# A change to a kernel

A Trainium2 kernel in raw Bass for eight cores. Each change is traced through the code before it is run; then its result is given, and at the end why.

## The inputs

From the reference program:

~~~python
kernel_name = 'mk_prb_d1_jaxref_2048_5a4065'
def setup_inputs(seed: int = 0):
    np.random.seed(seed)
    _w = jnp.asarray
    def _L0_attn_setup():
        import jax, jax.numpy as jnp
        import numpy as np
        NUM_HEADS = 16
        LN_EPS = 1e-05
        def _rope(x):
            S, D = (x.shape[-2], x.shape[-1])
            rot = D // 2
            inv_freq = 1.0 / 10000.0 ** (jnp.arange(0, rot, 2, dtype=jnp.float32) / rot)
            ang = jnp.arange(S, dtype=jnp.float32)[:, None] * inv_freq[None, :]
            ang = jnp.repeat(ang, 2, axis=-1)
            cos, sin = (jnp.cos(ang), jnp.sin(ang))
            xr, xp = (x[..., :rot], x[..., rot:])
            x1, x2 = (xr[..., 0::2], xr[..., 1::2])
            rot_half = jnp.stack((-x2, x1), axis=-1).reshape(xr.shape)
            xr = xr * cos + rot_half * sin
            return jnp.concatenate([xr, xp], axis=-1)
        key = jax.random.key(seed)
        k1, k2, k3 = jax.random.split(key, 3)
        B, S, D = (4, 2048, 2048)
        X = jax.random.normal(k1, (B, S, D), dtype=jnp.float32)
        ln_w = jnp.ones((D,), dtype=jnp.float32)
        ln_b = jnp.zeros((D,), dtype=jnp.float32)
        W_in = jax.random.normal(k2, (D, 3 * D), dtype=jnp.float32) * 0.02
        W_out = jax.random.normal(k3, (D, D), dtype=jnp.float32) * 0.02
        return {'X': X, 'ln_w': ln_w, 'ln_b': ln_b, 'W_in': W_in, 'W_out': W_out}
    _L0_attn_in = _L0_attn_setup()
    def _L0_ffn_setup():
        import jax, jax.numpy as jnp
        import numpy as np
        ZERO_POINT = 128.0
        def _dequant(wq, scale):
            return (wq.astype(jnp.float32) - ZERO_POINT) * scale[:, None]
        key = jax.random.key(seed)
        ks = jax.random.split(key, 7)
        H, I = (2048, 8192)
        B, S = (2, 2048)
        hidden_state = jax.random.normal(ks[0], (B, S, H), dtype=jnp.float32)
        gate_w = jax.random.randint(ks[1], (I, H), 0, 256, dtype=jnp.int32)
        up_w = jax.random.randint(ks[2], (I, H), 0, 256, dtype=jnp.int32)
        down_w = jax.random.randint(ks[3], (H, I), 0, 256, dtype=jnp.int32)
        gate_scale = jax.random.uniform(ks[4], (I,), dtype=jnp.float32) * 0.02
        up_scale = jax.random.uniform(ks[5], (I,), dtype=jnp.float32) * 0.02
        down_scale = jax.random.uniform(ks[6], (H,), dtype=jnp.float32) * 0.02
        return {'hidden_state': hidden_state, 'gate_w': gate_w, 'gate_scale': gate_scale, 'up_w': up_w, 'up_scale': up_scale, 'down_w': down_w, 'down_scale': down_scale}
    _L0_ffn_in = _L0_ffn_setup()
    _d = {
        "L0_attn_X": _L0_attn_in["X"],
        "L0_attn_ln_w": _L0_attn_in["ln_w"],
        "L0_attn_ln_b": _L0_attn_in["ln_b"],
        "L0_attn_W_in": _L0_attn_in["W_in"],
        "L0_attn_W_out": _L0_attn_in["W_out"],
        "L0_ffn_gate_w": _L0_ffn_in["gate_w"],
        "L0_ffn_gate_scale": _L0_ffn_in["gate_scale"],
        "L0_ffn_up_w": _L0_ffn_in["up_w"],
        "L0_ffn_up_scale": _L0_ffn_in["up_scale"],
        "L0_ffn_down_w": _L0_ffn_in["down_w"],
        "L0_ffn_down_scale": _L0_ffn_in["down_scale"],
    }
    _x0 = _d["L0_attn_X"]
    _d["L0_attn_X"] = jax.random.normal(jax.random.fold_in(jax.random.key(seed), 1), (4, 2048, 2048), dtype=_x0.dtype)
    del _x0
    return _d
~~~

## The kernel

This version passes the check below. Parts that the changes do not touch are left out, as marked.

~~~python
import math
from contextlib import ExitStack
import numpy as np
import ml_dtypes
import concourse.bass as bass
import concourse.mybir as mybir
from concourse.bass_utils import run_bass_kernel_spmd
F32 = mybir.dt.float32
BF16 = mybir.dt.bfloat16
AF = mybir.ActivationFunctionType
ALU = mybir.AluOpType
AX = mybir.AxisListType
BF = ml_dtypes.bfloat16
B, S, D, NH, DH, II = 4, 2048, 2048, 16, 128, 8192
ND = D // 128
NT = S // 128
NTO = 8
NI = II // 128
SCALE = 1.0 / math.sqrt(DH)
EPS = 1e-5
INV_D = 1.0 / D
def tiles_of(p):
    if p:
        return ([(k + x, t) for k, n in (("Q", 2), ("K", 4)) for t in range(n) for x in "RP"]
                + [("V", t) for t in range(16)])
    out = []
    for t in range(4):
        if t < 2:
            out += [("QR", t), ("QP", t)]
        out += [("KR", t), ("KP", t)] + [("V", 4 * t + i) for i in range(4)]
    return out
TILES = [tiles_of(p) for p in range(8)]
PLACE = [{t: i for i, t in enumerate(ts)} for ts in TILES]
TURNS = [[t for t in ts if t[0][1:] == "R"] for ts in TILES]
SQUARES = [("Q", 0, 0), ("Q", 1, 0), ("K", 0, 0), ("K", 1, 0), ("K", 0, 1), ("K", 1, 1)]
SQUARE_STEP = [20, 29, 39, 43, 47, 52]
NORM_STEP = [25, 28, 31, 35, 41, 42, 45, 46, 50, 51, 55, 58]
NORM_TURN = [False] * 4 + [True, False] * 3 + [True, True]
DEN_STEP = [5] * 7 + [7]
def plan_of(p):
    work = []
    for i, (kind, t) in enumerate(TILES[p]):
        work += [(0.5 if kind == "V" else 1.0, ("mm", i, c)) for c in range(ND)]
        if kind[1:] == "P":
# ... lines 45 to 52 left out
PLAN = [None] + [plan_of(p) for p in range(1, 8)]
EARLY = [0, 1, 2, 4, 5, 7]
FILL = [[] for _ in range(64)]
for _i in range(len(EARLY) * 14):
    FILL[24 + _i * 40 // (len(EARLY) * 14)].append((_i // 14, _i % 14))
LATE = [8, 9] + EARLY + [3, 6] + list(range(10, 32))
BATCHES = [[0], [1], [2], [3], [4, 5, 6, 7], [8, 9, 10, 11], [12, 13, 14, 15]]
class Program:
    def __init__(self, nc, st):
        self.nc = nc
        d = {}
        def din(name, shape, dtype):
            d[name] = nc.dram_tensor(name, shape, dtype, kind="ExternalInput").ap()
        din("xb", [S, D], F32)
        din("wip", [24, 128, 4096], F32)
        din("wop", [4, 128, 8192], F32)
        din("gbp", [32, 128, 4096], BF16)
        din("ubp", [32, 128, 4096], BF16)
# ... lines 71 to 80 left out
        d["out"] = nc.dram_tensor("out", [NTO * 128, D], F32, kind="ExternalOutput").ap()
        d["xns"] = nc.dram_tensor("xns", [128, ND, 1024], BF16, kind="Internal").ap()
        d["ctxs"] = nc.dram_tensor("ctxs", [NH, 128, 1024], BF16, kind="Internal").ap()
        self.d = d
        def at(name, shape, dtype, offset):
            return nc.alloc_sbuf_tensor_at(name, shape, dtype, offset=offset)
# ... lines 87 to 113 left out
        self.qm = at("qm", [128, 2], F32, c + 5632)
        self.km = at("km", [128, 2], F32, c + 5664)
        self.biasc = [at(f"biasc{i}", [128, 2], F32, c + 5696 + 32 * i) for i in range(2)]
        a = 22272
        self.xn2 = [at(f"xn2_{k}", [128, ND * 512], BF16, a + 16384 * k) for k in range(4)]
        self.cos = at("cos_sb", [128, S], F32, 87808)
        self.sin = at("sin_sb", [128, S], F32, 96000)
        self.k2 = [at(f"k2_{i}", [128, 2 * S], BF16, 104192 + 8192 * i) for i in range(2)]
        self.q2 = [at(f"q2_{i}", [128, 2 * 1024], BF16, 120576 + 4096 * i) for i in range(2)]
        self.v2 = [at(f"v2_{i}", [128, NT * 256], BF16, 128768 + 8192 * i) for i in range(2)]
        self.wbf = [at(f"wbf{i}", [128, 4096], BF16, 145152 + 8192 * i) for i in range(3)]
        self.wf32 = [at(f"wf32_{i}", [128, 512], F32, 169728 + 2048 * i) for i in range(4)]
        self.ebig = at("ebig", [128, 16 * 512], BF16, 177920)
        self.tsum = at("tsum", [128, 2048], F32, 194304)
        self.es = [at(f"es{i}", [128, 512], F32, 202496 + 2048 * i) for i in range(2)]
        self.rb = at("rb", [128, 512], F32, 206592)
        self.rraw = [at(f"rraw{i}", [128, 512], BF16, 208640 + 1024 * i) for i in range(2)]
        self.ra = [at(f"ra{i}", [128, 512], F32, 210688 + 2048 * i) for i in range(2)]
        self.rs = at("rs", [128, 512], F32, 214784)
        self.sqb = at("sqb", [128, 1024], BF16, 216832)
        self.ctx = [at(f"ctx{i}", [128, 2 * 1024], BF16, 218880 + 4096 * i) for i in range(2)]
        xt_at = [a + 32768, a + 40960, a + 49152, a + 57344, 177920, 186112, 194304, 112384,
                 a + 49152, a + 57344, 177920, 186112, 194304, 112384, 136960, 218880]
        self.xt = [at(f"xt{t}", [128, D], F32, o) for t, o in enumerate(xt_at)]
        self.xnst = [at("xnst0", [128, 8, 512], BF16, 136960), at("xnst1", [128, 8, 512], BF16, 218880)]
        self.bt = [at(f"bt{i}", [128, 128], F32, 202496 + 512 * i) for i in range(4)]
        self.ri = at("ri", [128, 512], F32, 206592)
        self.ctxf = at("ctxf", [128, NH * 1024], BF16, a)
        self.wob = [at(f"wob{i}", [128, 8192], BF16, a + 32768 + 16384 * i) for i in range(2)]
        self.wof = [[at(f"wof{w}{i}", [128, 512], F32, o + 2048 * i) for i in range(4)]
                    for w, o in enumerate((208640, 218880))]
        self.acc = at("out_acc", [128, NTO * D], F32, 87808)
        self.hfm = at("hfm", [128, NI * 512], BF16, a)
        self.xnfm = at("xnfm", [128, ND * 1024], BF16, 153344)
        self.wstage = at("wstage", [128, 16384], BF16, 186112)
        self.sgp = at("sgp", [128, 512], F32, 218880)
        self.sup = at("sup", [128, 512], F32, 220928)
        self.dsc = [at(f"dsc{i}", [128, 512], F32, 222976 + 2048 * i) for i in range(2)]
        ws = self.wstage
        self.gb2 = [ws[:, p * 4096:(p + 1) * 4096] for p in range(2)]
        self.ub2 = [ws[:, 8192 + p * 4096:8192 + (p + 1) * 4096] for p in range(2)]
        self.dw2 = [ws[:, q * 8192:(q + 1) * 8192] for q in range(2)]
        self.bank = [nc.alloc_psum_tensor(f"bank{i}", [128, 512], F32) for i in range(8)]
# ... lines 157 to 166 left out
        sem = lambda name: st.enter_context(nc.semaphore(name))
# ... lines 168 to 176 left out
        self.s_r2 = sem("s_r2")
        self.s_sc = sem("s_sc")
        self.s_xha = sem("s_xha")
        self.s_xhp = sem("s_xhp")
        self.s_bt = sem("s_bt")
        self.s_bT = sem("s_bT")
        self.s_ri = sem("s_ri")
        self.s_tr = sem("s_tr")
        self.s_te = sem("s_te")
        self.s_tn = sem("s_tn")
        self.s_xd = [sem(f"s_xd{i}") for i in range(2)]
        self.s_wl = [sem(f"s_wl{i}") for i in range(4)]
        self.s_wc = sem("s_wc")
        self.s_pj = sem("s_pj")
        self.s_ev = sem("s_ev")
        self.s_tu = sem("s_tu")
        self.s_ta = sem("s_ta")
        self.s_ts = sem("s_ts")
        self.s_ro = sem("s_ro")
        self.s_sq = sem("s_sq")
        self.s_nm = sem("s_nm")
        self.s_nr = sem("s_nr")
        self.s_bi = sem("s_bi")
        self.s_ms = sem("s_ms")
        self.s_ex = sem("s_ex")
        self.s_av = sem("s_av")
        self.s_sm = sem("s_sm")
        self.s_es = sem("s_es")
        self.s_dn = sem("s_dn")
        self.s_rc = sem("s_rc")
        self.s_cx = sem("s_cx")
        self.s_cd = [sem(f"s_cd{i}") for i in range(2)]
        self.s_cl = sem("s_cl")
        self.s_wol = [sem(f"s_wol{i}") for i in range(4)]
        self.s_woc = sem("s_woc")
        self.s_po = sem("s_po")
        self.s_poe = sem("s_poe")
        self.s_pf = sem("s_pf")
        self.s_pp = sem("s_pp")
        self.s_poa = sem("s_poa")
        self.s_xl = sem("s_xl")
        self.s_ds = [sem(f"s_ds{i}") for i in range(2)]
        self.s_r1p = sem("s_r1p")
        self.s_lg = [sem(f"s_lg{i}") for i in range(2)]
        self.s_lu = [sem(f"s_lu{i}") for i in range(2)]
        self.s_ld = [sem(f"s_ld{i}") for i in range(2)]
# ... lines 223 to 239 left out
    def evicted(self, p, tile):
        return 28 * p + PLACE[p][tile] + 1
    def turned(self, p, tile):
        return 6 * p + TURNS[p].index(tile) + 1
    def sync(self, e):
        d = self.d
        self.load_x(e, 0)
        for i, (name, dst) in enumerate([("lnwc", self.lnw), ("lnbc", self.lnb), ("idf", self.idf)]):
            e.dma_start(out=dst[:, :], in_=d[name][:, :]).then_inc(self.s_const[i], 16)
        for t in (1, 2, 3):
            self.load_x(e, t)
        self.load_w(e, 0)
        for i, (name, dst) in enumerate([("pmat", self.pm), ("cosp", self.cos), ("sinp", self.sin)]):
            e.dma_start(out=dst[:, :], in_=d[name][:, :]).then_inc(self.s_const[3 + i], 16)
        self.load_w(e, 1)
        for t in (4, 5, 6, 7):
            self.load_x(e, t)
        self.load_w(e, 2)
        e.wait_ge(self.s_tr, 16)
        for t in (8, 9):
            self.load_x(e, t)
        self.spill_x(e, 0)
        e.wait_ge(self.s_tr, 32)
        for t in (10, 11, 12, 13):
            self.load_x(e, t)
        self.spill_x(e, 1)
        e.wait_ge(self.s_xd[0], 32)
        self.load_x(e, 14)
        e.wait_ge(self.s_xd[1], 32)
        self.load_x(e, 15)
        self.load_w(e, 3)
        self.load_w(e, 4)
        for i, (name, dst) in enumerate([("gscp", self.gsc), ("uscp", self.usc)]):
            e.dma_start(out=dst[:, :], in_=d[name][:, :]).then_inc(self.s_const[6 + i], 16)
        for g in range(7):
            self.load_w(e, 3 * (g + 1) + 2)
            if g:
                self.spill_ctx(e, 2 * g - 1)
            if g < 6:
                self.load_w(e, 3 * (g + 2))
            self.spill_ctx(e, 2 * g)
            if g < 6:
                self.load_w(e, 3 * (g + 2) + 1)
        e.wait_ge(self.s_ro, 6 * 8)
        e.wait_ge(self.s_pj, 28 * 8)
        for n in range(8):
            self.load_wo(e, n)
        for q in range(2):
            e.wait_ge(self.s_cd[q], 16 * 6)
        for h in range(12):
            self.load_ctx(e, h)
        self.spill_ctx(e, 13)
        for n in range(8, 16):
            self.load_wo(e, n)
        for q in range(2):
            e.wait_ge(self.s_cd[q], 16 * 7)
            self.load_ctx(e, 12 + q)
        for n in range(16, 32):
            self.load_wo(e, n)
        e.wait_ge(self.s_cx, 32)
        for q in range(2):
            e.dma_start(out=self.xnfm[:, q * 8192:(q + 1) * 8192], in_=d["xns"][:, 8 * q:8 * q + 8, :]
                        ).then_inc(self.s_xl, 16)
        for n in range(32, 48):
            self.load_wo(e, n)
        for i in range(2):
            self.load_gu(e, 0, i)
        for n in range(48, 64):
            self.load_wo(e, n)
        e.wait_ge(self.s_woc, 64)
        for tg in range(2):
            for fg in range(2):
                if tg:
                    e.wait_ge(self.s_tv, 12 + 4 * fg)
                self.load_ds(e, tg, fg)
            for i in range(32):
                if tg or i >= 2:
                    self.load_gu(e, tg, i)
            for m in range(16):
                par = m % 2
                if m < 2:
                    e.wait_ge(self.s_u, tg * 64 + 64)
                else:
                    e.wait_ge(self.s_dp, tg * 16 + m - 1)
                e.dma_start(out=self.dw2[par], in_=d["dwp"][m, :, :]).then_inc(self.s_ld[par], 16)
                if m in (7, 11):
                    fg = m // 4 + 1
                    e.wait_ge(self.s_tv, tg * 16 + 4 * (fg - 1))
                    self.load_ds(e, tg, fg)
        e.wait_ge(self.s_st, 16 * 32)
    def load_x(self, e, t):
        e.dma_start(out=self.xt[t][:, :], in_=self.d["xb"][t * 128:(t + 1) * 128, :]).then_inc(self.s_ldx[t], 16)
    def load_w(self, e, j):
        for q in range(8):
            n = 8 * j + q
            if n >= 4:
                e.wait_ge(self.s_wc, n - 3)
            e.dma_start(out=self.wf32[n % 4][:, :], in_=self.d["wip"][j, :, q * 512:(q + 1) * 512]
                        ).then_inc(self.s_wl[n % 4], 16)
    def spill_x(self, e, k):
        for q in range(2):
            e.wait_ge(self.s_tn, 16 * k + 8 * q + 8)
            e.dma_start(out=self.d["xns"][:, 8 * q:8 * q + 8, k * 512:(k + 1) * 512], in_=self.xnst[q][:, :, :]
                        ).then_inc(self.s_xd[q], 16)
    def spill_ctx(self, e, h):
        e.wait_ge(self.s_cx, 2 * h + 2)
        e.dma_start(out=self.d["ctxs"][h, :, :], in_=self.ctx[h // 2 % 2][:, (h % 2) * 1024:(h % 2 + 1) * 1024]
                    ).then_inc(self.s_cd[h % 2], 16)
    def load_ctx(self, e, h):
        e.dma_start(out=self.ctxf[:, h * 1024:(h + 1) * 1024], in_=self.d["ctxs"][h, :, :]).then_inc(self.s_cl, 16)
    def load_wo(self, e, n):
        if n >= 4:
            e.wait_ge(self.s_woc, n - 3)
        e.dma_start(out=self.wof[n >= 16][n % 4][:, :], in_=self.d["wop"][n // 16, :, (n % 16) * 512:(n % 16 + 1) * 512]
                    ).then_inc(self.s_wol[n % 4], 16)
    def load_gu(self, e, tg, i):
        n, par = tg * 32 + i, i % 2
        if i < 2:
            if tg:
                e.wait_ge(self.s_dp, tg * 16)
        else:
            e.wait_ge(self.s_u, (n - 2) * 2 + 2)
        e.dma_start(out=self.gb2[par], in_=self.d["gbp"][i, :, :]).then_inc(self.s_lg[par], 16)
        e.dma_start(out=self.ub2[par], in_=self.d["ubp"][i, :, :]).then_inc(self.s_lu[par], 16)
    def load_ds(self, e, tg, fg):
        e.dma_start(out=self.dsc[fg % 2][:, :], in_=self.d["dsp"][fg, :, :]).then_inc(self.s_ds[fg % 2], 16)
    def tensor(self, e):
        self.first_tensor(e)
        self.attn_tensor(e)
        self.out_tensor(e)
        self.ffn_tensor(e)
    def first_tensor(self, e):
        e.wait_ge(self.s_const[2], 16)
        e.wait_ge(self.s_vconst, 4)
        for k in range(4):
# ... lines 375 to 388 left out
                    e.wait_ge(self.s_te, n - 3)
                    if n - 4 < 32:
                        e.wait_ge(self.s_tn, n - 3)
                for i in range(4):
                    m = e.transpose(self.pst[n % 4][:, i * 128:(i + 1) * 128],
                                    self.xt[4 * k + i][:, c * 128:(c + 1) * 128], self.idf[:, :])
                m.then_inc(self.s_tr, 1)
            for i, (kind, t) in enumerate(TILES[0]):
                if (t // 4 if kind == "V" else t) != k:
                    continue
                if i in (0, 2, 4):
                    e.wait_ge(self.s_wc, 4 * i + 8)
                if i == 0 or (kind, t) in (("QR", 1), ("KR", 2), ("KR", 3)):
                    e.wait_ge(self.s_te, 16 * k + 16)
                for c in range(ND):
                    self.proj_tensor(e, 0, i, c)
                if kind[1:] == "P":
                    self.turn_tensor(e, 0, TURNS[0].index((kind[0] + "R", t)))
                if kind == "V" and t in (8, 9, 10, 11):
                    for j in (2 * (t - 8), 2 * (t - 8) + 1):
                        self.norm_tensor(e, 0, j)
        for j in range(8, 12):
            self.norm_tensor(e, 0, j)
    def proj_tensor(self, e, p, i, c):
        kind, t = TILES[p][i]
        n = 28 * p + i
        if c == 0 and n >= 2:
            e.wait_ge(self.s_ev, n - 1)
        if kind == "V":
            m = e.matmul(self.pj[n % 2][:, 0:256],
                         self.xn2[t // 4][:, c * 512 + (t % 4) * 128:c * 512 + (t % 4) * 128 + 128],
                         self.wbf[2][:, c * 256:c * 256 + 256], start=(c == 0), stop=(c == ND - 1))
        else:
            half = 128 if kind[1] == "P" else 0
            m = e.matmul(self.pj[n % 2][:, :],
                         self.wbf[0 if kind[0] == "Q" else 1][:, c * 256 + half:c * 256 + half + 128],
                         self.xn2[t][:, c * 512:c * 512 + 512], start=(c == 0), stop=(c == ND - 1))
        if c == ND - 1:
            m.then_inc(self.s_pj, 1)
    def turn_tensor(self, e, p, r):
        n = 6 * p + r
        e.wait_ge(self.s_ev, self.evicted(p, TURNS[p][r]))
        if p == 0 and r == 0:
            e.wait_ge(self.s_const[3], 16)
        if n:
            e.wait_ge(self.s_ts, n)
        if p and r == 0:
            e.wait_ge(self.s_nr, 12 * p)
        e.matmul(self.ptu[:, :], self.pm[:, :], self.rraw[n % 2][:, :], start=True, stop=True
                 ).then_inc(self.s_tu, 1)
# ... lines 439 to 456 left out
    def nbank(self, p, j):
        return self.ptu if p and NORM_TURN[j] else self.pmi
    def attn_tensor(self, e):
        for n in range(64 * 8):
# ... lines 461 to 467 left out
            else:
                e.wait_ge(self.s_te, 64)
            e.matmul(self.psc[n % 2][:, :], self.k2[g % 2][:, hh * 2048 + kb * 128:hh * 2048 + (kb + 1) * 128],
                     self.q2[g % 2][:, hh * 1024 + qg * 512:hh * 1024 + qg * 512 + 512],
                     start=True, stop=True).then_inc(self.s_ms, 1)
            if g < 7:
                p = g + 1
                for what in PLAN[p][s]:
                    if what[0] == "mm":
                        i, c = what[1:]
                        if c == 0 and TILES[p][i] == ("QR", 0):
                            e.wait_ge(self.s_wc, 24 * p + 8)
                        if c == 0 and TILES[p][i] == ("KR", 0):
                            e.wait_ge(self.s_wc, 24 * p + 16)
                        if c == 0 and TILES[p][i] == ("V", 0):
                            e.wait_ge(self.s_wc, 24 * p + 24)
                        self.proj_tensor(e, p, i, c)
                    elif what[0] == "turn":
                        self.turn_tensor(e, p, what[1])
                    else:
                        self.norm_tensor(e, p, what[1])
            else:
                for k, h in FILL[s]:
                    self.early_tensor(e, k, h)
            if n >= 2:
                self.context_tensor(e, n - 2)
            if kb == DEN_STEP[g] and n >= 16:
                self.den_tensor(e, n // 16 - 1)
        self.context_tensor(e, 510)
        self.context_tensor(e, 511)
    def context_tensor(self, e, m):
        g, u, kb = m // 64, m // 16, m % 16
        hh = m % 64 // 32
        e.wait_ge(self.s_ex, m + 1)
        if m % 64 < 16:
            e.wait_ge(self.s_ev, self.evicted(g, ("V", kb)))
        if kb == 0 and u >= 2:
            e.wait_ge(self.s_cx, u - 1)
        e.matmul(self.pcx[u % 2][:, :], self.v2[g % 2][:, kb * 256 + hh * 128:kb * 256 + (hh + 1) * 128],
                 self.ebig[:, kb * 512:kb * 512 + 512], start=(kb == 0), stop=(kb == 15)).then_inc(self.s_av, 1)
    def den_tensor(self, e, u):
        e.wait_ge(self.s_es, u + 1)
        if u:
            e.wait_ge(self.s_rc, u)
        p = u // 4 + 1
        if u == 0:
            e.wait_ge(self.s_nr, 12)
        elif p < 8 and u % 4 in (1, 2):
            e.wait_ge(self.s_nr, 12 * p + (4 if u % 4 == 1 else 10))
        e.matmul(self.pmi[:, :], self.ones_f[:, :], self.es[u % 2][:, :], start=True, stop=True
                 ).then_inc(self.s_dn, 1)
    def early_tensor(self, e, k, h):
        if h == 0:
            if k == 0:
                e.wait_ge(self.s_ev, 28 * 8)
                e.wait_ge(self.s_cl, 16 * 14)
                e.wait_ge(self.s_woc, 16)
            if k >= 2:
                e.wait_ge(self.s_pp, k - 1)
        tb = EARLY[k]
        m = e.matmul(self.po[k % 2][:, :], self.ctxf[:, h * 1024 + tb * 128:h * 1024 + (tb + 1) * 128],
                     self.wob[0][:, h * 512:(h + 1) * 512], start=(h == 0), stop=(h == 13))
        if h == 13:
            m.then_inc(self.s_pf, 1)
    def out_tensor(self, e):
        e.wait_ge(self.s_woc, 32)
        e.wait_ge(self.s_pp, 5)
        for h in range(14):
            self.outproj(e, 0, h, 0)
        self.den_tensor(e, 31)
        e.wait_ge(self.s_pp, 6)
        for h in range(14):
            self.outproj(e, 1, h, 0)
        e.wait_ge(self.s_cx, 32)
        for i in (0, 1):
            for h in (14, 15):
                self.outproj(e, i, h, 0)
        for i in range(2, 32):
            if i in (16, 24):
                e.wait_ge(self.s_woc, 2 * i + 16)
            if i < 4:
                e.wait_ge(self.s_poe, i - 1)
            elif i < 10:
                e.wait_ge(self.s_poa, i - 3)
            else:
                e.wait_ge(self.s_poe, i - 7)
            first = 14 if i < 8 else 0
            for h in range(first, NH):
                self.outproj(e, i, h, first)
    def outproj(self, e, i, h, first):
        fg, tb = LATE[i] // NTO, LATE[i] % NTO
        m = e.matmul(self.po[i % 2][:, :], self.ctxf[:, h * 1024 + tb * 128:h * 1024 + (tb + 1) * 128],
                     self.wob[fg % 2][:, h * 512:(h + 1) * 512], start=(h == first), stop=(h == NH - 1))
        if h == NH - 1:
            m.then_inc(self.s_po, 1)
    def ffn_tensor(self, e):
        e.wait_ge(self.s_poe, 26)
        for tg in range(2):
            for ic in range(NI):
                isc, i2, sl = ic // 2, ic % 2, ic % 2
                n, par = tg * NI + ic, isc % 2
                for gate in (True, False):
# ... lines 570 to 582 left out
                    m.then_inc(self.s_g if gate else self.s_u, 1)
                    if gate and ic >= 2:
                        self.hsum_tensor(e, tg, ic - 2)
            self.hsum_tensor(e, tg, NI - 2)
            self.hsum_tensor(e, tg, NI - 1)
            for fg in range(4):
                for pc in range(4):
# ... lines 590 to 596 left out
                    for tb in range(4):
                        if pc == 0 and fg:
                            e.wait_ge(self.s_tv, tg * 16 + (fg - 1) * 4 + tb + 1)
                        for i in range(16):
                            m = e.matmul(self.pd[tb][:, :],
                                         self.hfm[:, (pc * 16 + i) * 512 + tb * 128:(pc * 16 + i) * 512 + tb * 128 + 128],
                                         self.dw2[par][:, i * 512:(i + 1) * 512],
                                         start=(pc == 0 and i == 0), stop=False)
                        if tb == 3:
                            m.then_inc(self.s_dp, 1)
# ... lines 607 to 609 left out
    def hsum_tensor(self, e, tg, ic):
        e.wait_ge(self.s_h, tg * NI + ic + 1)
        if ic == 0 and tg:
            e.wait_ge(self.s_he, tg)
        e.matmul(self.phs[:, :], self.ones_bb[:, :], self.hfm[:, ic * 512:(ic + 1) * 512],
                 start=(ic == 0), stop=(ic == NI - 1)).then_inc(self.s_hs, 1)
    def vmark(self, inst):
        inst.then_inc(self.s_vself, 1)
        self.nv += 1
    def vector(self, e):
        for dst, val in ((self.ones_bb, 1.0), (self.ones_f, 1.0), (self.n128, -128.0), (self.eps_c, EPS)):
            e.memset(dst[:, :], val).then_inc(self.s_vconst, 1)
        self.first_vector(e)
        self.attn_vector(e)
        self.ffn_vector(e)
# ... lines 625 to 673 left out
    def rows_vector(self, e, k):
        e.wait_ge(self.s_ri, k + 1)
        for c in range(ND):
            n = 16 * k + c
            if k and c % 8 == 0:
                e.wait_ge(self.s_xd[c // 8], 16)
            e.wait_ge(self.s_te, n + 1)
            e.tensor_mul(self.xnst[c // 8][:, c % 8, :], self.pst[n % 4][:, :], self.ri[:, :]
                         ).then_inc(self.s_tn, 1)
# ... lines 683 to 698 left out
    def norm_vector(self, e, p, j):
        kind, h, half = SQUARES[j // 2]
        o = (0 if kind == "Q" else 2 + 2 * half) + j % 2
        e.wait_ge(self.s_nm, 12 * p + j + 1)
        e.reduce_max(self.mx[:, h, o:o + 1], self.nbank(p, j)[:, :], axis=AX.X).then_inc(self.s_nr, 1)
    def bound_vector(self, e, p):
        e.wait_ge(self.s_nr, 12 * p + 12)
        self.vmark(e.reduce_max(self.qm[:, :], self.mx[:, :, 0:2], axis=AX.X))
        self.vmark(e.reduce_max(self.km[:, :], self.mx[:, :, 2:6], axis=AX.X))
        e.wait_ge(self.s_vself, self.nv)
        self.vmark(e.tensor_add(self.qm[:, :], self.qm[:, :], self.km[:, :]))
        e.wait_ge(self.s_vself, self.nv)
        if p >= 2:
            e.wait_ge(self.s_ex, 64 * (p - 1))
        e.tensor_scalar(self.biasc[p % 2][:, :], self.qm[:, :], -0.5 * SCALE, None, ALU.mult).then_inc(self.s_bi, 1)
    def attn_vector(self, e):
        for n in range(64 * 8):
            g, s, u, kb = n // 64, n % 64, n // 16, n % 16
            if kb == 0 and u:
                self.sum_vector(e, u - 1, 2)
            if kb == DEN_STEP[g] + (g < 7) and u:
                self.scale_vector(e, u - 1)
            if kb == 8:
# ... lines 722 to 734 left out
        for k in range(len(EARLY)):
            e.wait_ge(self.s_po, k + 3)
            a = self.acc[:, EARLY[k] * D:EARLY[k] * D + 512]
            e.tensor_add(a, a, self.po[k % 2][:, :]).then_inc(self.s_poa, 1)
# ... lines 739 to 757 left out
    def scale_vector(self, e, u):
# ... lines 759 to 765 left out
        if g < 7:
            if g >= 2:
                e.wait_ge(self.s_cd[h % 2], 16 * (g - 1))
            dst, o = self.ctx[g % 2], h % 2 * 1024 + qg * 512
        else:
# ... lines 771 to 805 left out
    def amark(self, inst):
        inst.then_inc(self.s_aself, 1)
        self.na += 1
    def scalar(self, e):
        self.first_scalar(e)
        self.attn_scalar(e)
        self.out_scalar(e)
        self.ffn_scalar(e)
    def first_scalar(self, e):
# ... lines 815 to 822 left out
        for k in range(4):
# ... lines 824 to 828 left out
            for c in range(ND):
                n = 16 * k + c
                e.wait_ge(self.s_tr, n + 1)
                e.activation(self.xn2[k][:, c * 512:(c + 1) * 512], self.pst[n % 4][:, :], AF.Identity,
                             bias=self.lnb[:, c:c + 1], scale=self.lnw[:, c:c + 1]).then_inc(self.s_te, 1)
            for i, (kind, t) in enumerate(TILES[0]):
                if (t // 4 if kind == "V" else t) != k:
                    continue
                self.evict_scalar(e, 0, i)
                if kind == "KP" and k < 3:
                    self.stats_scalar(e, 4 + k)
                if kind == "V" and t in (7, 8, 9, 10):
                    self.square_scalar(e, 0, t - 7)
        self.square_scalar(e, 0, 4)
        self.square_scalar(e, 0, 5)
    def stats_scalar(self, e, b):
        ts = BATCHES[b]
        lo, hi = ts[0], ts[-1] + 1
        e.wait_ge(self.s_mv, hi)
        self.amark(e.activation(self.lnv[:, lo:hi], self.mv[:, lo:hi, 1], AF.Ln, bias=self.eps_c[:, :]))
        e.wait_ge(self.s_aself, self.na)
        e.activation(self.rstd[:, lo:hi], self.lnv[:, lo:hi], AF.Exp, scale=-0.5).then_inc(self.s_rs, 1)
        e.wait_ge(self.s_v1, b + 1)
        self.amark(e.activation(self.ln2[:, lo:hi], self.v1[:, lo:hi], AF.Ln, bias=self.eps_c[:, :]))
        e.wait_ge(self.s_aself, self.na)
        e.activation(self.ir2[:, lo:hi], self.ln2[:, lo:hi], AF.Exp, scale=0.5)
        e.activation(self.r2[:, lo:hi], self.ln2[:, lo:hi], AF.Exp, scale=-0.5).then_inc(self.s_r2, 1)
# ... lines 856 to 874 left out
    def square_scalar(self, e, p, j):
        kind, h, half = SQUARES[j]
        if 6 * p + j:
            e.wait_ge(self.s_nm, 12 * p + 2 * j)
        e.wait_ge(self.s_ro, self.turned(p, (kind + "R", 2 * half + 1)))
        e.wait_ge(self.s_ev, self.evicted(p, (kind + "P", 2 * half + 1)))
        if kind == "Q":
            src = self.q2[p % 2][:, h * 1024:(h + 1) * 1024]
        else:
            src = self.k2[p % 2][:, h * 2048 + half * 1024:h * 2048 + half * 1024 + 1024]
        e.activation(self.sqb[:, :], src, AF.Square).then_inc(self.s_sq, 1)
    def attn_scalar(self, e):
        for n in range(64 * 8):
# ... lines 888 to 898 left out
            if g < 7:
                for what in PLAN[g + 1][s]:
                    if what[0] == "mm" and what[2] == ND - 1:
                        self.evict_scalar(e, g + 1, what[1])
                if s in SQUARE_STEP:
# ... lines 904 to 910 left out
    def out_scalar(self, e):
        for i in [0, 1] + list(range(8, 32)):
            fg, tb = LATE[i] // NTO, LATE[i] % NTO
            e.wait_ge(self.s_po, i + 1)
            e.activation(self.acc[:, tb * D + fg * 512:tb * D + fg * 512 + 512], self.po[i % 2][:, :], AF.Copy
                         ).then_inc(self.s_poe, 1)
    def ffn_scalar(self, e):
        d = self.d
        for tg in range(2):
            for ic in range(NI):
                n, sl = tg * NI + ic, ic % 2
                e.wait_ge(self.s_g, n + 1)
                if ic:
                    e.wait_ge(self.s_h, n)
                elif tg == 0:
                    e.wait_ge(self.s_woc, 64)
                elif tg:
                    e.wait_ge(self.s_ga, 16 * tg)
                e.activation(self.sgp[:, :], self.pg[sl][:, :], AF.Silu, scale=self.gsc[:, ic:ic + 1]
                             ).then_inc(self.s_sg, 1)
                e.wait_ge(self.s_u, n + 1)
                e.activation(self.sup[:, :], self.pu[sl][:, :], AF.Identity, scale=self.usc[:, ic:ic + 1]
                             ).then_inc(self.s_su, 1)
            for fg in range(4):
                for t4 in range(4):
                    n, t = tg * 16 + fg * 4 + t4, tg * 4 + t4
                    if n:
                        e.wait_ge(self.s_ax, n)
                    e.dma_start(out=self.xst[:, :], in_=d["xb"][t * 128:(t + 1) * 128, fg * 512:(fg + 1) * 512]
                                ).then_inc(self.s_xs, 16)
                    e.wait_ge(self.s_ad, n + 1)
                    e.dma_start(out=d["out"][t * 128:(t + 1) * 128, fg * 512:(fg + 1) * 512],
                                in_=self.acc[:, t * D + fg * 512:t * D + fg * 512 + 512]).then_inc(self.s_st, 16)
    def gpsimd(self, e):
        self.cast_pool(e, 0)
        self.cast_pool(e, 1)
        self.turn_pool(e, 0, 0)
        self.rows_pool(e, 1)
        self.cast_pool(e, 2)
        self.turn_pool(e, 0, 1)
        self.turn_pool(e, 0, 2)
        self.turn_pool(e, 0, 3)
        self.rows_pool(e, 2)
        self.cast_pool(e, 3)
        self.turn_pool(e, 0, 4)
        self.rows_pool(e, 3)
        self.turn_pool(e, 0, 5)
        self.cast_pool(e, 4)
        for g in range(7):
            p = g + 1
            for s in range(64):
                for what in PLAN[p][s]:
                    if what[0] == "turn":
                        self.turn_pool(e, p, what[1])
                if s < 16 and s % 2:
                    self.cast_part(e, 3 * p + 2, s // 2)
                if p < 7 and 16 <= s < 32 and s % 2:
                    self.cast_part(e, 3 * p + 3, (s - 16) // 2)
                if p < 7 and 40 <= s < 56 and s % 2:
                    self.cast_part(e, 3 * p + 4, (s - 40) // 2)
        e.wait_ge(self.s_pj, 28 * 8)
        for n in range(32):
            self.cast_out(e, n)
        for n in range(32, 64):
            if n % 16 == 0:
                e.wait_ge(self.s_po, 10 if n == 32 else 16)
            self.cast_out(e, n)
        for tg in range(2):
            for ic in range(NI):
                n = tg * NI + ic
                e.wait_ge(self.s_su, n + 1)
                if ic == 0:
                    if tg:
                        e.wait_ge(self.s_dt, 16 * tg)
                    else:
                        e.wait_ge(self.s_po, 32)
                e.tensor_mul(self.hfm[:, ic * 512:(ic + 1) * 512], self.sgp[:, :], self.sup[:, :]
                             ).then_inc(self.s_h, 1)
            for fg in range(4):
                for tb in range(4):
                    n, t = tg * 16 + fg * 4 + tb, tg * 4 + tb
                    a = self.acc[:, t * D + fg * 512:t * D + fg * 512 + 512]
                    e.wait_ge(self.s_tv, n + 1)
                    e.tensor_add(a, a, self.sgp[:, :]).then_inc(self.s_ga, 1)
    def cast_out(self, e, n):
        e.wait_ge(self.s_wol[n % 4], 16 * (n // 4 + 1))
        e.tensor_copy(self.wob[n // 16 % 2][:, (n % 16) * 512:(n % 16 + 1) * 512], self.wof[n >= 16][n % 4][:, :]
                      ).then_inc(self.s_woc, 1)
    def cast_pool(self, e, j):
        for q in range(8):
            self.cast_part(e, j, q)
    def cast_part(self, e, j, q):
        p, w, n = j // 3, j % 3, 8 * j + q
        e.wait_ge(self.s_wl[n % 4], 16 * (n // 4 + 1))
        if q == 0 and p:
            e.wait_ge(self.s_pj, self.evicted(p - 1, (("QP", 1), ("KP", 3), ("V", 15))[w]))
        e.tensor_copy(self.wbf[w][:, q * 512:(q + 1) * 512], self.wf32[n % 4][:, :]).then_inc(self.s_wc, 1)
    def rows_pool(self, e, k):
        e.wait_ge(self.s_sc, 4 + k)
        for t in range(4 * k, 4 * k + 4):
            e.tensor_scalar(self.xt[t][:, :], self.xt[t][:, :], self.sc[:, t:t + 1], self.nm[:, t:t + 1],
                            ALU.mult, ALU.add).then_inc(self.s_xhp, 1)
    def turn_pool(self, e, p, r):
        kind, t = TURNS[p][r]
        n = 6 * p + r
        e.wait_ge(self.s_ev, self.evicted(p, (kind, t)))
        if n == 0:
            e.wait_ge(self.s_const[4], 16)
        if n >= 2:
            e.wait_ge(self.s_ro, n - 1)
        e.tensor_mul(self.ra[n % 2][:, :], self.rraw[n % 2][:, :], self.cos[:, t * 512:(t + 1) * 512]
                     ).then_inc(self.s_ta, 1)
def build_program():
    nc = bass.Bass("TRN2", target_bir_lowering=False)
    with ExitStack() as st:
        p = Program(nc, st)
        with nc.Block() as blk:
            blk.sync(p.sync)
            blk.tensor(p.tensor)
            blk.vector(p.vector)
            blk.scalar(p.scalar)
            blk.gpsimd(p.gpsimd)
    return nc
def host_prep(inputs):
    X = np.asarray(inputs["L0_attn_X"], dtype=np.float32)
# ... lines 1036 to 1044 left out
    ds = np.asarray(inputs["L0_ffn_down_scale"], dtype=np.float32)
    wip = np.empty((24, 128, 4096), np.float32)
    turned = np.concatenate([np.arange(0, 64), np.arange(128, 192), np.arange(192, 256), np.arange(64, 128)])
    for g in range(8):
        for w, base in enumerate((0, 2048, 4096)):
            blk = W_in[:, base + 2 * g * 128: base + 2 * g * 128 + 256]
            if w < 2:
                blk = blk[:, turned]
            wip[g * 3 + w] = blk.reshape(16, 128, 256).transpose(1, 0, 2).reshape(128, 4096)
    wop = np.empty((4, 128, 8192), np.float32)
    for fg in range(4):
        blk = W_out[:, fg * 512:(fg + 1) * 512]
        wop[fg] = blk.reshape(16, 128, 512).transpose(1, 0, 2).reshape(128, 8192)
    def pack_gu(wq):
        a = wq.astype(np.float32).astype(BF)
        a = a.reshape(32, 256, 16, 128)
        return np.ascontiguousarray(a.transpose(0, 3, 2, 1)).reshape(32, 128, 4096)
# ... lines 1062 to 1066 left out
    shared = dict(
        wip=wip, wop=wop, gbp=gbp, ubp=ubp, dwp=dwp,
        lnwc=np.ascontiguousarray(ln_w.reshape(ND, 128).T),
        lnbc=np.ascontiguousarray(ln_b.reshape(ND, 128).T),
# ... lines 1071 to 1096 left out
def kernel(**inputs):
    in_maps = host_prep(inputs)
    nc = build_program()
    res = run_bass_kernel_spmd(nc, in_maps, core_ids=list(range(8)))
    Y = np.empty((B, S, D), np.float32)
    for c in range(8):
        b, qh = c // 2, c % 2
        off = qh * 1024
        Y[b, off:off + 1024, :] = res.results[c]["out"]
    return Y
~~~

## The check

Each version is built for the chip and then run in the instruction-level simulator with its race detector on. The run must end, and the outputs must be finite and agree with the reference within bounds. A version can fail by a data race, a semaphore race, a deadlock, NaN or inf, wrong values, a read of memory that it has not written, or a refusal by the build. The simulator fills memory that was never written with NaN and refuses most reads of bytes that still belong to an earlier tile.

## Change 1, to the kernel above

~~~diff
--- before.py
+++ after.py
@@ -122,7 +122,6 @@
         self.q2 = [at(f"q2_{i}", [128, 2 * 1024], BF16, 120576 + 4096 * i) for i in range(2)]
         self.v2 = [at(f"v2_{i}", [128, NT * 256], BF16, 128768 + 8192 * i) for i in range(2)]
         self.wbf = [at(f"wbf{i}", [128, 4096], BF16, 145152 + 8192 * i) for i in range(3)]
-        self.wf32 = [at(f"wf32_{i}", [128, 512], F32, 169728 + 2048 * i) for i in range(4)]
         self.ebig = at("ebig", [128, 16 * 512], BF16, 177920)
         self.tsum = at("tsum", [128, 2048], F32, 194304)
         self.es = [at(f"es{i}", [128, 512], F32, 202496 + 2048 * i) for i in range(2)]
@@ -140,8 +139,6 @@
         self.ri = at("ri", [128, 512], F32, 206592)
         self.ctxf = at("ctxf", [128, NH * 1024], BF16, a)
         self.wob = [at(f"wob{i}", [128, 8192], BF16, a + 32768 + 16384 * i) for i in range(2)]
-        self.wof = [[at(f"wof{w}{i}", [128, 512], F32, o + 2048 * i) for i in range(4)]
-                    for w, o in enumerate((208640, 218880))]
         self.acc = at("out_acc", [128, NTO * D], F32, 87808)
         self.hfm = at("hfm", [128, NI * 512], BF16, a)
         self.xnfm = at("xnfm", [128, ND * 1024], BF16, 153344)
@@ -185,8 +182,7 @@
         self.s_te = sem("s_te")
         self.s_tn = sem("s_tn")
         self.s_xd = [sem(f"s_xd{i}") for i in range(2)]
-        self.s_wl = [sem(f"s_wl{i}") for i in range(4)]
-        self.s_wc = sem("s_wc")
+        self.s_wd = [sem(f"s_wd{i}") for i in range(3)]
         self.s_pj = sem("s_pj")
         self.s_ev = sem("s_ev")
         self.s_tu = sem("s_tu")
@@ -207,8 +203,7 @@
         self.s_cx = sem("s_cx")
         self.s_cd = [sem(f"s_cd{i}") for i in range(2)]
         self.s_cl = sem("s_cl")
-        self.s_wol = [sem(f"s_wol{i}") for i in range(4)]
-        self.s_woc = sem("s_woc")
+        self.s_wo = [sem(f"s_wo{i}") for i in range(4)]
         self.s_po = sem("s_po")
         self.s_poe = sem("s_poe")
         self.s_pf = sem("s_pf")
@@ -248,13 +243,10 @@
             e.dma_start(out=dst[:, :], in_=d[name][:, :]).then_inc(self.s_const[i], 16)
         for t in (1, 2, 3):
             self.load_x(e, t)
-        self.load_w(e, 0)
         for i, (name, dst) in enumerate([("pmat", self.pm), ("cosp", self.cos), ("sinp", self.sin)]):
             e.dma_start(out=dst[:, :], in_=d[name][:, :]).then_inc(self.s_const[3 + i], 16)
-        self.load_w(e, 1)
         for t in (4, 5, 6, 7):
             self.load_x(e, t)
-        self.load_w(e, 2)
         e.wait_ge(self.s_tr, 16)
         for t in (8, 9):
             self.load_x(e, t)
@@ -267,46 +259,30 @@
         self.load_x(e, 14)
         e.wait_ge(self.s_xd[1], 32)
         self.load_x(e, 15)
-        self.load_w(e, 3)
-        self.load_w(e, 4)
         for i, (name, dst) in enumerate([("gscp", self.gsc), ("uscp", self.usc)]):
             e.dma_start(out=dst[:, :], in_=d[name][:, :]).then_inc(self.s_const[6 + i], 16)
         for g in range(7):
-            self.load_w(e, 3 * (g + 1) + 2)
             if g:
                 self.spill_ctx(e, 2 * g - 1)
-            if g < 6:
-                self.load_w(e, 3 * (g + 2))
             self.spill_ctx(e, 2 * g)
-            if g < 6:
-                self.load_w(e, 3 * (g + 2) + 1)
         e.wait_ge(self.s_ro, 6 * 8)
         e.wait_ge(self.s_pj, 28 * 8)
-        for n in range(8):
-            self.load_wo(e, n)
         for q in range(2):
             e.wait_ge(self.s_cd[q], 16 * 6)
         for h in range(12):
             self.load_ctx(e, h)
         self.spill_ctx(e, 13)
-        for n in range(8, 16):
-            self.load_wo(e, n)
         for q in range(2):
             e.wait_ge(self.s_cd[q], 16 * 7)
             self.load_ctx(e, 12 + q)
-        for n in range(16, 32):
-            self.load_wo(e, n)
         e.wait_ge(self.s_cx, 32)
         for q in range(2):
             e.dma_start(out=self.xnfm[:, q * 8192:(q + 1) * 8192], in_=d["xns"][:, 8 * q:8 * q + 8, :]
                         ).then_inc(self.s_xl, 16)
-        for n in range(32, 48):
-            self.load_wo(e, n)
         for i in range(2):
             self.load_gu(e, 0, i)
-        for n in range(48, 64):
-            self.load_wo(e, n)
-        e.wait_ge(self.s_woc, 64)
+        for fg in range(4):
+            e.wait_ge(self.s_wo[fg], 64)
         for tg in range(2):
             for fg in range(2):
                 if tg:
@@ -329,13 +305,6 @@
         e.wait_ge(self.s_st, 16 * 32)
     def load_x(self, e, t):
         e.dma_start(out=self.xt[t][:, :], in_=self.d["xb"][t * 128:(t + 1) * 128, :]).then_inc(self.s_ldx[t], 16)
-    def load_w(self, e, j):
-        for q in range(8):
-            n = 8 * j + q
-            if n >= 4:
-                e.wait_ge(self.s_wc, n - 3)
-            e.dma_start(out=self.wf32[n % 4][:, :], in_=self.d["wip"][j, :, q * 512:(q + 1) * 512]
-                        ).then_inc(self.s_wl[n % 4], 16)
     def spill_x(self, e, k):
         for q in range(2):
             e.wait_ge(self.s_tn, 16 * k + 8 * q + 8)
@@ -347,11 +316,6 @@
                     ).then_inc(self.s_cd[h % 2], 16)
     def load_ctx(self, e, h):
         e.dma_start(out=self.ctxf[:, h * 1024:(h + 1) * 1024], in_=self.d["ctxs"][h, :, :]).then_inc(self.s_cl, 16)
-    def load_wo(self, e, n):
-        if n >= 4:
-            e.wait_ge(self.s_woc, n - 3)
-        e.dma_start(out=self.wof[n >= 16][n % 4][:, :], in_=self.d["wop"][n // 16, :, (n % 16) * 512:(n % 16 + 1) * 512]
-                    ).then_inc(self.s_wol[n % 4], 16)
     def load_gu(self, e, tg, i):
         n, par = tg * 32 + i, i % 2
         if i < 2:
@@ -397,7 +361,7 @@
                 if (t // 4 if kind == "V" else t) != k:
                     continue
                 if i in (0, 2, 4):
-                    e.wait_ge(self.s_wc, 4 * i + 8)
+                    e.wait_ge(self.s_wd[i // 2], 32)
                 if i == 0 or (kind, t) in (("QR", 1), ("KR", 2), ("KR", 3)):
                     e.wait_ge(self.s_te, 16 * k + 16)
                 for c in range(ND):
@@ -476,11 +440,11 @@
                     if what[0] == "mm":
                         i, c = what[1:]
                         if c == 0 and TILES[p][i] == ("QR", 0):
-                            e.wait_ge(self.s_wc, 24 * p + 8)
+                            e.wait_ge(self.s_wd[0], 32 * (p + 1))
                         if c == 0 and TILES[p][i] == ("KR", 0):
-                            e.wait_ge(self.s_wc, 24 * p + 16)
+                            e.wait_ge(self.s_wd[1], 32 * (p + 1))
                         if c == 0 and TILES[p][i] == ("V", 0):
-                            e.wait_ge(self.s_wc, 24 * p + 24)
+                            e.wait_ge(self.s_wd[2], 32 * (p + 1))
                         self.proj_tensor(e, p, i, c)
                     elif what[0] == "turn":
                         self.turn_tensor(e, p, what[1])
@@ -521,7 +485,7 @@
             if k == 0:
                 e.wait_ge(self.s_ev, 28 * 8)
                 e.wait_ge(self.s_cl, 16 * 14)
-                e.wait_ge(self.s_woc, 16)
+                e.wait_ge(self.s_wo[0], 64)
             if k >= 2:
                 e.wait_ge(self.s_pp, k - 1)
         tb = EARLY[k]
@@ -530,7 +494,7 @@
         if h == 13:
             m.then_inc(self.s_pf, 1)
     def out_tensor(self, e):
-        e.wait_ge(self.s_woc, 32)
+        e.wait_ge(self.s_wo[1], 64)
         e.wait_ge(self.s_pp, 5)
         for h in range(14):
             self.outproj(e, 0, h, 0)
@@ -544,7 +508,7 @@
                 self.outproj(e, i, h, 0)
         for i in range(2, 32):
             if i in (16, 24):
-                e.wait_ge(self.s_woc, 2 * i + 16)
+                e.wait_ge(self.s_wo[i // 8], 64)
             if i < 4:
                 e.wait_ge(self.s_poe, i - 1)
             elif i < 10:
@@ -923,7 +887,7 @@
                 if ic:
                     e.wait_ge(self.s_h, n)
                 elif tg == 0:
-                    e.wait_ge(self.s_woc, 64)
+                    e.wait_ge(self.s_po, 32)
                 elif tg:
                     e.wait_ge(self.s_ga, 16 * tg)
                 e.activation(self.sgp[:, :], self.pg[sl][:, :], AF.Silu, scale=self.gsc[:, ic:ic + 1]
@@ -942,39 +906,39 @@
                     e.dma_start(out=d["out"][t * 128:(t + 1) * 128, fg * 512:(fg + 1) * 512],
                                 in_=self.acc[:, t * D + fg * 512:t * D + fg * 512 + 512]).then_inc(self.s_st, 16)
     def gpsimd(self, e):
-        self.cast_pool(e, 0)
-        self.cast_pool(e, 1)
+        self.weights_pool(e, 0)
+        self.weights_pool(e, 1)
+        self.weights_pool(e, 2)
         self.turn_pool(e, 0, 0)
         self.rows_pool(e, 1)
-        self.cast_pool(e, 2)
         self.turn_pool(e, 0, 1)
         self.turn_pool(e, 0, 2)
         self.turn_pool(e, 0, 3)
         self.rows_pool(e, 2)
-        self.cast_pool(e, 3)
+        self.weights_pool(e, 3)
         self.turn_pool(e, 0, 4)
         self.rows_pool(e, 3)
         self.turn_pool(e, 0, 5)
-        self.cast_pool(e, 4)
+        self.weights_pool(e, 4)
         for g in range(7):
             p = g + 1
             for s in range(64):
                 for what in PLAN[p][s]:
                     if what[0] == "turn":
                         self.turn_pool(e, p, what[1])
-                if s < 16 and s % 2:
-                    self.cast_part(e, 3 * p + 2, s // 2)
-                if p < 7 and 16 <= s < 32 and s % 2:
-                    self.cast_part(e, 3 * p + 3, (s - 16) // 2)
-                if p < 7 and 40 <= s < 56 and s % 2:
-                    self.cast_part(e, 3 * p + 4, (s - 40) // 2)
+                if s == 1:
+                    self.weights_pool(e, 3 * p + 2)
+                if p < 7 and s == 17:
+                    self.weights_pool(e, 3 * p + 3)
+                if p < 7 and s == 41:
+                    self.weights_pool(e, 3 * p + 4)
         e.wait_ge(self.s_pj, 28 * 8)
-        for n in range(32):
-            self.cast_out(e, n)
-        for n in range(32, 64):
-            if n % 16 == 0:
-                e.wait_ge(self.s_po, 10 if n == 32 else 16)
-            self.cast_out(e, n)
+        for fg in range(4):
+            if fg >= 2:
+                e.wait_ge(self.s_po, 10 if fg == 2 else 16)
+            for q in range(4):
+                e.dma_start(out=self.wob[fg % 2][:, q * 2048:(q + 1) * 2048],
+                            in_=self.d["wop"][fg, :, q * 2048:(q + 1) * 2048]).then_inc(self.s_wo[fg], 16)
         for tg in range(2):
             for ic in range(NI):
                 n = tg * NI + ic
@@ -992,19 +956,13 @@
                     a = self.acc[:, t * D + fg * 512:t * D + fg * 512 + 512]
                     e.wait_ge(self.s_tv, n + 1)
                     e.tensor_add(a, a, self.sgp[:, :]).then_inc(self.s_ga, 1)
-    def cast_out(self, e, n):
-        e.wait_ge(self.s_wol[n % 4], 16 * (n // 4 + 1))
-        e.tensor_copy(self.wob[n // 16 % 2][:, (n % 16) * 512:(n % 16 + 1) * 512], self.wof[n >= 16][n % 4][:, :]
-                      ).then_inc(self.s_woc, 1)
-    def cast_pool(self, e, j):
-        for q in range(8):
-            self.cast_part(e, j, q)
-    def cast_part(self, e, j, q):
-        p, w, n = j // 3, j % 3, 8 * j + q
-        e.wait_ge(self.s_wl[n % 4], 16 * (n // 4 + 1))
-        if q == 0 and p:
+    def weights_pool(self, e, j):
+        p, w = j // 3, j % 3
+        if p:
             e.wait_ge(self.s_pj, self.evicted(p - 1, (("QP", 1), ("KP", 3), ("V", 15))[w]))
-        e.tensor_copy(self.wbf[w][:, q * 512:(q + 1) * 512], self.wf32[n % 4][:, :]).then_inc(self.s_wc, 1)
+        for h in range(2):
+            e.dma_start(out=self.wbf[w][:, h * 2048:(h + 1) * 2048], in_=self.d["wip"][j, :, h * 2048:(h + 1) * 2048]
+                        ).then_inc(self.s_wd[w], 16)
     def rows_pool(self, e, k):
         e.wait_ge(self.s_sc, 4 + k)
         for t in range(4 * k, 4 * k + 4):
~~~

### Trace

1. Hunks in order.
 - `wf32`, `wof` staging tiles deleted (169728–177920; 208640–216832; 218880–227072).
 - `s_wl`, `s_wc` become `s_wd[3]`; `s_wol`, `s_woc` become `s_wo[4]`.
 - `sync` loses every `load_w` and `load_wo` with their waits; `e.wait_ge(self.s_woc, 64)` becomes four waits on `s_wo[fg]` at 64.
 - Tensor waits move to `s_wd` (first_tensor, attn_tensor) and `s_wo` (early_tensor, out_tensor).
 - Scalar: `s_woc, 64` becomes `s_po, 32` before the first `sgp` write.
 - `gpsimd`: `cast_pool`/`cast_part`/`cast_out` become DMAs from F32 `wip`/`wop` straight into BF16 `wbf`/`wob`; `weights_pool(2)` moves up.

2. Legality. `e.dma_start(out=self.wbf[w][:, h * 2048:...], in_=self.d["wip"][j, :, ...])` is F32 to BF16, [128, 2048] on both sides. The Trainium skill's DMA page ties a casting DMA to the GpSimd queue, and these are in `gpsimd`. The halves h=0,1 cover 0–4096, the whole of `wbf`; q=0..3 by 2048 covers 0–8192, the whole of `wob`. The source tensors remain F32 in `host_prep`. The descriptor rings need 16 KiB per partition; the smallest printed offset is a = 22272, and `c` is defined in left-out lines, so that reserve cannot be confirmed here. Each DMA is about 128 long rows, a small descriptor count.

3. Are the `s_wd` thresholds right? Per (p, w) there are two DMAs of +16. p=0: 32; p=1: 64; p=7: 256. The tensor waits `32 * (p + 1)`. For p=0, i=0 is QR0 (w 0), i=2 is KR0 (w 1), i=4 is V0 (w 2), so `s_wd[i // 2]` names the right one. Two DMAs in flight share a semaphore, but only their full sum is waited for. Could a DMA of p+1 help meet the wait of p? It is issued after `s_pj >= evicted(p, ...)`, which comes from matmuls already behind the wait for p. No partial count can be mistaken.

4. Is `wbf` overwritten while being read? For j=3 (p=1, w=0) the pool waits `s_pj >= evicted(0, ("QP",1))`. In `tiles_of(0)` QP1 has index 9, so the wait is 10, and QR0, QP0, QR1 all precede it. For j=4: KP3 of p=0 is the last K tile. For j=5 at g=0, s=1: V15, index 27, wait 28. Middle, p=4, w=1: KP3 has index 11, after all four Q and eight K tiles, wait 28*3+12 = 96 for the load of j=13. Last, j=23 at g=6, s=1: wait 196. The semaphore sits on the last matmul of a tile, and matmuls complete in order, so the reads are over. The previous write of the slot is also behind, since those matmuls waited for it.

5. Does the new Pool order make a cycle? Old `q == 0` positions were s=1, 17 and 41; the new calls stand at s=1, 17, 41 with the same `s_pj` waits, and Pool no longer waits on `s_wl` or `s_wol`. `weights_pool(2)` has p=0 and no wait, so raising it above `turn_pool(0, 0)` adds no dependency. `weights_pool(3)` keeps its place between turns 3 and 4. Tensor for plan p waits on `s_wd[0]` whose DMA Pool issued in the previous group. No cycle appears.

6. First writes into `wbf` (145152–169728) come with no wait. Who else holds those bytes then? `xt14`/`xnst0` end at 136960+8192 = 145152; `xt4` starts at 177920. Nothing printed overlaps.

7. `wob`. Pool first waits `s_pj >= 224`, so the readers of `xn2[2]`, `xn2[3]` (55040–87808) are done. fg=0 and 1 load at once; fg=2 into `wob[0]` waits `s_po >= 10`. LATE positions 2..9 hold tiles with fg 0 (EARLY, 3, 6), and 10..15 plus 0,1 hold fg 1, so ten increments mean `wob[0]` is finished, the early partial matmuls included by queue order. fg=3 waits 16: `wob[1]` is finished after i=15. Readers: early waits `s_wo[0]` 64 = 4*16; out_tensor waits `s_wo[1]` 64; i=16 waits `s_wo[2]`, i=24 waits `s_wo[3]`. At i=16 the tensor has already given s_po = 16, so Pool can supply both.

8. Removed sync waits. `load_x(8)`, `(9)` replace `xt2`, `xt3` after `s_tr >= 16`; `(10..13)` replace `xt4..7` after 32. Those count transposes of the very tiles, so the lost `s_wc` waits did not carry that order. Loads 14 and 15 keep `s_xd` waits.

9. Do the spills lose an order? `spill_ctx` still waits `s_cx >= 2h+2`. The interleaved `load_w` waits counted casts and gave no completion of an earlier spill, so the relation between `s_cd` increments is not altered. `load_ctx` keeps `s_pj`, `s_cd` waits; early_tensor takes the full 16*14 of `s_cl`.

10. `load_gu(0, 0..1)` now runs right after `s_cx >= 32`, formerly after casts gated by `s_po`. It writes 186112–218880: upper `ebig`, `tsum`, `es`, `rb`, `rraw`, `ra`, `rs`, `sqb`. `es` and `rb` feed the scaling that raises `s_cx` to 32; `ebig` is read by context matmuls before it; `rraw`, `ra`, `rs` are closed by `s_ro >= 48`; `sqb` matmuls precede the norms that `bound_vector` needed before g=7's bias. The old `wof[0]` at 208640 is gone. sum_vector and scale_vector are partly left out; their printed place in attn_vector is before these points.

11. `xnfm` (153344–186112) covers `wbf1`, `wbf2` and lower `ebig`. Sync waited `s_pj >= 224` and `s_cx >= 32`; the loads into `wbf` precede those matmuls. Ordered.

12. Scalar's `sgp` at 218880 aliases `ctx[0]`. The DMA reads of `ctx` are closed by `s_cd` at 112 for both q, then `load_ctx`, `s_cl`, early matmuls, and `s_po`. `out_scalar` already waits for 32 at i=31, so the wait cannot hang. `dsc` over `ctx[1]` follows the same `s_cd` waits on sync.

13. Pool's first `hfm` write waits `s_po >= 32`, after all reads of `ctxf` and `wob`, and the tensor's `s_wo` waits put the DMAs before. `acc` tile 7 over `wbf0` follows `s_ev >= 224`.

14. Weighing: no fault found. The rounding to BF16 stays one conversion from F32. The riskiest new access is the early `load_gu` over the attention scratch, closed by `e.wait_ge(self.s_cx, 32)` with `s_ro`. What remains open is the ring reserve and left-out lines. The forecast is that the version should pass.

Verdict before the run: it passes the check (chance of passing: 87 in 100).

### Result

The version failed with a semaphore race.

~~~text
SemaphoreRace: DVE (I-15593) waits for semaphore $164 s_cd0 >= 16, which can be met by SP (I-175) (incremented it to 16) and also by SP (I-179) (incremented it to 32): on hardware the wait may pass after either.
~~~

## Trying a fix

In `scale_vector` DVE waits `s_cd[h % 2] >= 16 * (g - 1)`. At g = 2 that is `s_cd0 >= 16`, meant for `spill_ctx(0)`; SP I-175 and I-179 are likely the spills of heads 0 and 2, raising it to 16 and 32. Head 2 starts at `s_cx >= 6`, reached in g = 1, before this DVE wait and without requiring the first spill to finish. Previously `load_w` DMAs followed each spill on SP's queue, and SP waited for their casts through `s_wc`; this likely carried the earlier spill's completion. Deleting those calls lost it, contrary to step 9. Both parities and SP's `16 * 6` wait are exposed. A spill needs its same-parity predecessor's completion. `spill_ctx` covers every spilled head; delaying spills behind DVE's wait would leave SP's wait exposed.

~~~diff
--- before.py
+++ after.py
@@ -312,4 +312,6 @@
                         ).then_inc(self.s_xd[q], 16)
     def spill_ctx(self, e, h):
+        if h >= 2:
+            e.wait_ge(self.s_cd[h % 2], 16 * (h // 2))
         e.wait_ge(self.s_cx, 2 * h + 2)
         e.dma_start(out=self.d["ctxs"][h, :, :], in_=self.ctx[h // 2 % 2][:, (h % 2) * 1024:(h % 2 + 1) * 1024]
~~~

Head 2 waits for 16, head 4 for 32, and head 13 for 96 on its own parity. Every later increment thus follows those counted by DVE or by SP's `16 * 6` wait. SP waits only for DMAs it already issued, so no cycle arises, and memory totals are unchanged. Another order formerly carried by the deleted casts, perhaps through left-out lines, could still surface; the printed `s_wd`, `s_wo`, `s_xd` and scratch accesses appear closed. Chance of passing: 82 in 100.

The patched version passed the check.

The run confirms that chaining same-parity spills removes the race; not run on a chip. The patch cures the fault and gives up only the overlap of two spills on one `s_cd`. "`load_w` DMAs followed each spill" is false: in g = 6 the `if g < 6` calls drop out, so `load_wo` followed heads 11, 12 and 13. SP's `16 * 6` wait was exposed for q = 0 only; no other place needs mending.

## Why change 1 failed

`load_w(8)` began by waiting `s_wc >= 61`; the last five casts counted had waited for full counts of `load_w(7)`, queued behind spill 0. The Trainium skill's DMA page has a semaphore write land after its SDMA engine's earlier writes, so over all 16 engines spill 0 had landed. It also warns that in-flight DMAs sharing a semaphore fill a count early: without those casts nothing kept spill 2 behind spill 0's landing, so a chip could overwrite `ctx[0]` mid-spill.

The trace in hindsight. Step 9 went wrong: "The interleaved `load_w` waits counted casts and gave no completion of an earlier spill, so the relation between `s_cd` increments is not altered." It stopped at the cast and did not follow the cast back to `e.wait_ge(self.s_wl[n % 4], 16 * (n // 4 + 1))`, whose load stood behind the spill on the SP queue.

Nor were the consumers of `s_cd` listed with their intermediate counts. Step 3 posed just this question for `s_wd`, where it closes, and it was never put to `s_cd`. Step 12's use of `s_cd` at 112 stands, because seven spills per parity give that full sum. Step 9's remark that `load_ctx` keeps its `s_cd` waits has the same hole, though the message does not report it: sync waits for `s_cd[0] >= 96` when seven even spills have been issued, so spill 12 could help to meet it in place of spill 10; the patched version closes this too. Step 14 named `load_gu` as the riskiest access instead.

To carry over. When staging loads and their waits are deleted from a DMA queue, trace what each wait proved about other DMAs issued earlier on that queue; then, for every semaphore shared by successive DMAs and waited for at an intermediate count, find what still makes the earlier one land before the later is issued, or what holds the later back until after the wait.
